# A change to a kernel

A Trainium2 kernel in raw Bass. Each change is traced through the code before it is run; then its result is given, and at the end why.

## The inputs

The reference program's inputs, by name, type and shape:

~~~text
L0_attn_x: float32 [8, 512, 128]
L0_ffn_weight: float32 [128, 128]
L1_attn_w_qkv: float32 [3072, 128]
L1_attn_w_out: float32 [128, 1024]
L1_attn_b_out: float32 [128]
L1_attn_ln_g: float32 [64]
L1_attn_ln_b: float32 [64]
L1_attn_w1: float32 [16, 64]
L1_attn_b1: float32 [16]
L1_attn_w2: float32 [1, 16]
L1_attn_b2: float32 [1]
L1_ffn_attn_norm_w: float32 [128]
L1_ffn_ffn_norm_w: float32 [128]
L1_ffn_wq: float32 [128, 128]
L1_ffn_wk: float32 [32, 128]
L1_ffn_wv: float32 [32, 128]
L1_ffn_wo: float32 [128, 128]
L1_ffn_gate_w: float32 [8, 128]
L1_ffn_expert_w: float32 [8, 128, 128]
~~~

## The kernel

This version passes the check below. Parts that the changes do not touch are left out, as marked.

~~~python
import concourse.bass as bass
from concourse import mybir
from contextlib import ExitStack
FP32 = mybir.dt.float32
BF16 = mybir.dt.bfloat16
ALU = mybir.AluOpType
ACT = mybir.ActivationFunctionType
AX = mybir.AxisListType
B, S, D = 8, 512, 128
R = 4
SEG = 64
TILES = B * R
CT = 8
CHUNKS = TILES // CT
DH, HEADS = 64, 16
PROJ = 16
TOP_K = 32
NSEL = 2 * TOP_K + 2
LOWEST = -3e38
HD4, KV4, NE = 8, 4, 8
KVD = KV4 * HD4
# ... lines 22 to 27 stand in the diff
RMS_EPS = 1e-6
LN_EPS = 1e-5
ROUND = 12582912.0
POS = 7.0
NEG = -8.0
def wait_alone(eng, sem, count, unit=1):
    if not isinstance(count, int):
        count = eng.to_reg(count)
        eng.wait_ge(sem, unit)
    eng.wait_ge(sem, count)
class Phase:
    def __init__(self, nc, ctx, tag=""):
        self.nc, self.ctx, self.tag, self.all_sems = nc, ctx, tag, []
    def sb(self, name, shape, dt=FP32):
        return self.ctx.enter_context(self.nc.sbuf_tensor(self.tag + name, shape, dt))
    def ps(self, name, shape, dt=FP32):
        return self.ctx.enter_context(self.nc.psum_tensor(self.tag + name, shape, dt))
    def sem(self, name):
        self.all_sems.append(self.nc.alloc_semaphore(name=self.tag + name))
        return self.all_sems[-1]
    def close(self):
        self.nc.clear_and_free_semaphores(self.all_sems)
        self.nc.all_engine_barrier()
    def sems(self, names):
        return {n: self.sem(n) for n in names.split()}
def dilated_and_ternary_phase(nc, top, dram):
    with ExitStack() as ctx:
        ph = Phase(nc, ctx, "a_")
        sm = ph.sems(
# ... lines 57 to 62 left out
        sm |= ph.sems("loaded_first loaded loaded_gate gate_zeroed zeroed ident_bf tern_abs tern_scale tern_steps tern_low tern_full "
                      "part1 rest1 part2 parts parts_psum parts_out mean_w mean_w_out eps")
        chunks = range(CHUNKS)
# ... lines 66 to 104 left out
        with nc.Block() as block:
            @block.sync
            def _(sp):
                for loads, sem in ((FIRST, "loaded_first"), (OTHERS, "loaded")):
                    for name, dst in loads:
                        sp.dma_start(dst[:], dram[name]).then_inc(sm[sem], 16)
                sp.wait_ge(sm["gate_zeroed"], 1)
                for name, dst in GATE:
                    sp.dma_start(dst, dram[name]).then_inc(sm["loaded_gate"], 16)
                for c in chunks:
                    sp.wait_ge(sm["s3_score"], done[c])
                    sp.dma_start(dram["scores"][:, 2 * S * c:2 * S * c + 2 * S]
                                 .rearrange("a (b p r) -> (a b) p r", b=2, r=R), score[c]).then_inc(score_kept, 16)
                sp.wait_ge(score_kept, 16 * CHUNKS)
            @block.vector
            def _(dve):
# ... lines 121 to 136 left out
                def ternary_weights():
# ... lines 138 to 155 left out
                    nc.vector.tensor_copy(part[:, 0, :], w[:, :]).then_inc(sm["part1"], 1)
                    dve.wait_ge(sm["part1"], 1)
                    nc.vector.tensor_tensor(rest[:, :], w[:, :], part[:, 0, :], ALU.subtract).then_inc(sm["rest1"], 1)
                    dve.wait_ge(sm["rest1"], 1)
                    nc.vector.tensor_copy(part[:, 1, :], rest[:, :]).then_inc(sm["part2"], 1)
                    dve.wait_ge(sm["part2"], 1)
                    nc.vector.tensor_tensor(part[:, 2, :], rest[:, :], part[:, 1, :], ALU.subtract)\
                        .then_inc(sm["parts"], 1)
                def other_weights():
                    dve.wait_ge(sm["loaded"], 16 * len(OTHERS))
                    nc.vector.tensor_reduce(
                        top.w_qmeanT[:, :], top.w_qkvT[:, 0:HEADS * DH].rearrange("p (h d) -> p d h", h=HEADS),
                        AX.X, ALU.add).then_inc(sm["mean_w"], 1)
                    nc.vector.tensor_copy(top.lower[:, :], top.lower_f[:, :])
                    nc.vector.tensor_copy(top.mask_bf[:, :], top.mask_f[:, :])
                    nc.vector.tensor_copy(top.batch_rows_bf[:, :, :], top.batch_rows[:, :, :])
                    nc.vector.tensor_scalar(top.qkv4T[:, :], top.qkv4T[:, :], top.norm_w[:, 0:1], None, ALU.mult)
                    nc.vector.tensor_scalar(top.gate_expT[:, :], top.gate_expT[:, :], top.norm_w[:, 1:2], None,
                                            ALU.mult)
                    dve.wait_ge(sm["mean_w"], 1)
                    nc.vector.tensor_scalar(top.w_qmeanT[:, :], top.w_qmeanT[:, :], 1.0 / HEADS, None, ALU.mult)\
                        .then_inc(sm["mean_w_out"], 1)
# ... lines 178 to 194 left out
                            expS[c][SEG * a:SEG * a + SEG, :, SEG * a:SEG * a + SEG], AX.X, ALU.add)
                    last.then_inc(sm["s1_sum"], 1)
                    dve.wait_ge(sm["s1_sum"], done[c])
                    nc.vector.scalar_tensor_tensor(out=tmp[c][:, :], in0=den[c][:, :], scalar=float(R * R),
                                                   in1=den[c][:, :], op0=ALU.mult, op1=ALU.mult)\
                        .then_inc(sm["s1_sq"], 1)
                for last_c, c in staggered:
                    if c is not None:
                        dve.wait_ge(sm["s1_O"], done[c])
                        stats(lambda t: PS[c][:, t, :], c, done[c], "s1_o")
                        dve.wait_ge(sm["s1_sq"], done[c])
                        nc.vector.scalar_tensor_tensor(out=tmp[c][:, :], in0=tmp[c][:, :], scalar=LN_EPS,
                                                       in1=mv[c][:, :, 1], op0=ALU.mult, op1=ALU.add)\
                            .then_inc(sm["s1_var"], 1)
                    if last_c is not None:
                        norm_scalars(last_c, done[last_c], "s1_o")
                for last_c, c in staggered:
                    if c is not None:
                        dve.wait_ge(sm["s1_x"], done[c])
                        stats(lambda t: X[c][:, t, :], c, done[c], "s2_")
                    if last_c is not None:
                        norm_scalars(last_c, done[last_c], "s2_")
# ... lines 217 to 222 stand in the diff
                                            apply_absolute_value=True).then_inc(sm["s2_absmax"], 1)
                    dve.wait_ge(sm["s2_absmax"], done[c])
                    nc.vector.tensor_scalar(sc[c][:, :], den[c][:, :], LN_EPS, 1.0 / POS, ALU.max, ALU.mult)\
                        .then_inc(sm["s2_scale"], 1)
                    dve.wait_ge(sm["s2_scale"], done[c])
                    nc.vector.reciprocal(den[c][:, :], sc[c][:, :]).then_inc(sm["s2_rscale"], 1)
                    dve.wait_ge(sm["s2_rscale"], done[c])
                    nc.vector.tensor_tensor(ratio[c][:, :, :], PS[c][:, :, :],
                                            den[c][:, :].rearrange("p (t o) -> p t o", o=1).broadcast_to([128, CT, D]),
                                            ALU.mult).then_inc(sm["s2_ratio"], 1)
                    dve.wait_ge(sm["s2_ratio"], done[c])
                    nc.vector.tensor_scalar(q[c][:, :, :], ratio[c][:, :, :], ROUND, ROUND,
                                            ALU.add, ALU.subtract).then_inc(sm["s2_q"], 1)
                for c in chunks:
                    dve.wait_ge(sm["s2_qT_psum"], done[c])
                    nc.vector.tensor_scalar(qT[c][:, :, :], PS[c][:, 0:CT // 2, :].bitcast(BF16), POS, NEG,
                                            ALU.min, ALU.max).then_inc(sm["s2_qT"], 1)
                    nc.vector.tensor_tensor(tmp[c][:, :], sc[c][:, :], sc[c][:, :], ALU.mult)\
                        .then_inc(sm["s2_sq"], 1)
                for last_c, c in staggered:
                    if c is not None:
                        dve.wait_ge(sm["s2_O"], done[c])
                        stats(lambda t: PS[c][:, t, :], c, done[c], "s2_o")
                        dve.wait_ge(sm["s2_sq"], done[c])
                        nc.vector.tensor_tensor(tmp[c][:, :], tmp[c][:, :], mv[c][:, :, 1], ALU.mult)\
                            .then_inc(sm["s2_var"], 1)
                    if last_c is not None:
                        dve.wait_ge(sm["s2_ostd"], done[last_c])
                        nc.vector.reciprocal(tmp[last_c][:, :], std[last_c][:, :]).then_inc(sm["s2_ors"], 1)
                        dve.wait_ge(sm["s2_ors"], done[last_c])
                        nc.vector.tensor_tensor(rs[last_c][:, :], tmp[last_c][:, :], sc[last_c][:, :], ALU.mult)\
                            .then_inc(sm["s2_ors2"], 1)
                        dve.wait_ge(sm["s2_ors2"], done[last_c])
# ... lines 256 to 262 stand in the diff
                        stats(lambda t: X[c][:, t, :], c, done[c], "s3_")
                    if last_c is not None:
                        norm_scalars(last_c, done[last_c], "s3_")
                for c in chunks:
                    dve.wait_ge(sm["s3_nT_psum"], done[c])
                    nc.vector.tensor_copy(nT[c][:, :, :], PS[c][:, :, :]).then_inc(sm["s3_nT"], 1)
                for last_c, c in staggered:
                    if c is not None:
                        dve.wait_ge(sm["s3_qm"], done[c])
                        stats(lambda t: PS[c][:, t, 0:DH], c, done[c], "s3_q")
                    if last_c is not None:
                        norm_scalars(last_c, done[last_c], "s3_q")
            @block.scalar
            def _(act):
                def normalise(dst, src, c, k):
                    for t in range(CT):
                        last = nc.scalar.activation(dst(t), src(t), ACT.Identity, bias=nb[c][:, t:t + 1],
                                                    scale=rs[c][:, t:t + 1])
                    return last
                def deviation(s, src, c, ready, eps=True):
                    act.wait_ge(sm[ready], done[c])
                    nc.scalar.activation(std[c][:, :], src(c), ACT.Sqrt,
# ... lines 285 to 296 left out
                for c in chunks:
                    act.wait_ge(sm["zeroed"], done[c])
# ... lines 299 to 353 left out
            def _(pool):
# ... lines 355 to 359 left out
                for c in chunks:
                    nc.gpsimd.memset(expS[c][:, :, :], 0.0).then_inc(sm["zeroed"], 1)
# ... lines 362 to 366 left out
            def _(pe):
# ... lines 368 to 373 left out
                pe.wait_ge(sm["parts"], 1)
# ... lines 375 to 434 left out
def gated_attention_phase(nc, top, dram):
    with ExitStack() as ctx:
        ph = Phase(nc, ctx, "b_")
        sm = ph.sems(
            "scores_in top8 replaced mask_row zeroed tok_psum tok mask_bf exp_gate gate_den gate rank_psum rank_sub "
            "rank rank_rows_psum rank_rows rank_wide selT plain sel gather_psum nonsel bars gathered "
            "qk_psum qk_out qk_out_a v_psum v_out c_psum c_out yuc_psum yu_copy yu dy "
            "dots_psum diag_d diag_a dmax dmax0 centred probs em dsum den rden probs_n blocks "
            "O_psum O_out Y_psum Y")
        NQ = TILES // 16
        SC = [ph.sb(f"SC{j}", [B, S]) for j in range(3)]
        top8 = ph.sb("top8", [B, 8])
        mask_row = ph.sb("mask_row", [B, S])
# ... lines 448 to 453 left out
        rank_rows = ph.sb("rank_rows", [B, S], BF16)
# ... lines 455 to 475 left out
        with nc.Block() as block:
            @block.sync
            def _(sp):
                sp.dma_start(SC[0][:, :], dram["scores"].rearrange("a (b s) -> (a b) s", b=B))\
                    .then_inc(sm["scores_in"], 16)
            @block.gpsimd
            def _(pool):
                nc.gpsimd.memset(SEL[:, :, NSEL - 1:NSEL], 1.0).then_inc(sm["zeroed"], 1)
                for Q in range(NQ):
                    nc.gpsimd.memset(PT[Q][:, :, :], 0.0).then_inc(sm["zeroed"], 1)
            @block.vector
            def _(dve):
# ... lines 488 to 538 left out
                nc.vector.tensor_scalar(means[:, 0, :], G[:, :, NSEL - 1], 1.0 / S, None, ALU.mult)
                nc.vector.tensor_scalar(means[:, 1, :], G[:, :, NSEL - 2], 1.0 / (S - TOP_K), None, ALU.mult)\
# ... lines 541 to 548 left out
                dve.wait_ge(sm["v_psum"], 1)
# ... lines 550 to 575 left out
                for Q in range(NQ):
# ... lines 577 to 579 left out
                    nc.vector.scalar_tensor_tensor(out=dsum[Q][:, :], in0=em[Q][:, :], scalar=float(S - TOP_K),
# ... lines 581 to 583 left out
                    nc.vector.reciprocal(dsum[Q][:, :], dsum[Q][:, :]).then_inc(sm["rden"], 1)
                    dve.wait_ge(sm["rden"], Q + 1)
# ... lines 586 to 588 left out
                    dve.wait_ge(sm["zeroed"], 1 + NQ)
# ... lines 590 to 620 left out
            def _(pe):
# ... lines 622 to 642 left out
                pe.wait_ge(sm["zeroed"], 1)
# ... lines 644 to 667 left out
                last.then_inc(sm["v_psum"], 1)
# ... lines 669 to 687 left out
                        at = place(h)
                        last = mm(dots[:, at // 4, 128 * (at % 4):128 * (at % 4) + 128],
                                  QK[rows, h // 2, 0, 128 * Q:128 * Q + 128], QK[rows, h // 2, 1, 128 * Q:128 * Q + 128])
                    last.then_inc(sm["dots_psum"], 1)
                for Q in range(NQ):
                    pe.wait_ge(sm["blocks"], Q + 1)
                    if Q:
                        pe.wait_ge(sm["O_out"], Q)
                    for h in range(HEADS):
                        rows = slice(DH * (h % 2), DH * (h % 2) + DH)
                        last = mm(P0[rows, h // 8, 128 * (h // 2 % 4):128 * (h // 2 % 4) + 128],
                                  V[:, Q, DH * h:DH * h + DH], PT[Q][:, place(h), :])
                    last.then_inc(sm["O_psum"], 1)
                    pe.wait_ge(sm["O_out"], Q + 1)
                    if Q:
                        pe.wait_ge(sm["Y"], Q)
                    for i in range(HEADS // 2):
                        mm(P0[:, 2, 0:D], OT[:, i, :], top.w_outT[:, i, :], i == 0, False)
                    mm(P0[:, 2, 0:D], top.batch_rows[:, Q, :], dY[:, :], False, True)
                    mm(P0[:, 2, D:2 * D], top.batch_rows[:, Q, :], yu[:, :]).then_inc(sm["Y_psum"], 1)
        ph.close()
def projection_phase(nc, top, dram):
# ... lines 710 to 716 stand in the diff
        y = [ph.sb(f"y{c}", [128, CT, D]) for c in two]
        aT = [ph.sb(f"aT{c}", [128, 2, S]) for c in two]
        Qp = [ph.sb(f"Qp{c}", [128, 3, 2, S], BF16) for c in two]
        Qr = [ph.sb(f"Qr{c}", [128, 2, S]) for c in two]
        Kp = [ph.sb(f"Kp{c}", [KVD, 3, 2, S], BF16) for c in two]
        Kr = [ph.sb(f"Kr{c}", [KVD, 2, S]) for c in two]
        st = [ph.sb(f"st{c}", [128, CT, 6]) for c in two]
        mv = [ph.sb(f"mv{c}", [128, CT, 2]) for c in two]
        std = [ph.sb(f"std{c}", [128, 2, CT]) for c in two]
        rs = [ph.sb(f"rs{c}", [128, 2, CT]) for c in two]
        nb = [ph.sb(f"nb{c}", [128, 2, CT]) for c in two]
        PA = [ph.ps(f"PA{c}", [128, CT, D]) for c in two]
        PB = [ph.ps(f"PB{c}", [128, CT, D]) for c in two]
        X, N4 = top.X, top.N4
        n_stored = [0, 0]
        STEPS = (("y", 0), ("y", 1), ("n", 0), ("n", 1), ("p", 0), ("p", 1), ("v", 0), ("y", 2), ("v", 1), ("y", 3),
                 ("n", 2), ("n", 3), ("p", 2), ("p", 3), ("v", 2), ("v", 3))
        with nc.Block() as block:
            @block.sync
            def _(sp):
                for k in range(CHUNKS):
# ... lines 738 to 745 stand in the diff
                            sp.dma_start(dram["k_store"](entry, slot, n),
                                         Kp[c][:, kpart:kpart + 1, b, :].broadcast_to([KVD, n, S]))\
                                .then_inc(stored[c], 16)
                            n_stored[c] += 2
                for c in two:
                    sp.wait_ge(stored[c], 16 * n_stored[c])
            @block.gpsimd
            def _(pool):
# ... lines 754 to 759 stand in the diff
                        tiles = slice(CT * k, CT * k + CT)
                        pool.wait_ge(sm["y"], k + 1)
                        nc.gpsimd.tensor_tensor(X[:, tiles, :], X[:, tiles, :], y[c][:, :, :], ALU.add)\
                            .then_inc(sm["x"], 1)
                    if step == "p":
                        for dst, src, s1, s2 in ((Kp, Kr, "k2", "k3"), (Qp, Qr, "q2", "q3")):
# ... lines 766 to 771 stand in the diff
                    for t in range(CT):
                        last = nc.vector.bn_stats(st[c][:, t, :], src(t))
                    last.then_inc(sm[s + "stats"], 1)
                    dve.wait_ge(sm[s + "stats"], k + 1)
                    for t in range(CT):
                        last = nc.vector.bn_aggr(mv[c][:, t, :], st[c][:, t, :])
                    last.then_inc(sm[s + "mv"], 1)
                def chunk_y(k):
                    c = k % 2
                    dve.wait_ge(sm["y_psum"], k + 1)
                    stats(lambda t: PA[c][:, t, :], c, k, "y_")
                    dve.wait_ge(sm["y_std"], k + 1)
                    nc.vector.reciprocal(rs[c][:, 0, :], std[c][:, 0, :]).then_inc(sm["y_rstd"], 1)
                    dve.wait_ge(sm["y_rstd"], k + 1)
                    dve.wait_ge(sm["y_mv"], k + 1)
                    nc.vector.scalar_tensor_tensor(out=nb[c][:, 0, :], in0=mv[c][:, :, 0], scalar=-1.0,
                                                   in1=rs[c][:, 0, :], op0=ALU.mult, op1=ALU.mult)\
                        .then_inc(sm["y_norm"], 1)
                def chunk_n(k):
                    c = k % 2
                    tiles = slice(CT * k, CT * k + CT)
                    dve.wait_ge(sm["x"], k + 1)
# ... lines 794 to 811 left out
                def chunk_p(k):
                    c = k % 2
                    dve.wait_ge(sm["k1"], k + 1)
                    nc.vector.tensor_tensor(Kr[c][:, :, :], PA[c][0:KVD, :, :].rearrange("p (b n) t -> p b (n t)", b=2),
                                            Kp[c][:, 0, :, :], ALU.subtract).then_inc(sm["kr"], 1)
                    dve.wait_ge(sm["q1"], k + 1)
                    nc.vector.tensor_tensor(Qr[c][:, :, :], PB[c][:, :, :].rearrange("p (b n) t -> p b (n t)", b=2),
                                            Qp[c][:, 0, :, :], ALU.subtract).then_inc(sm["qr"], 1)
                def chunk_v(k):
                    c = k % 2
                    dve.wait_ge(sm["v_psum"], k + 1)
                    if k == 0:
                        dve.wait_ge(sm["zeroed"], 2)
                    nc.vector.tensor_copy(top.V4[:, CT * k:CT * k + CT, :, 0:HD4],
                                          PB[c][:, 0:2, :].rearrange("p a (t g d) -> p (a t) g d", t=4, g=KV4))\
                        .then_inc(sm["v_ready"], 1)
# ... lines 828 to 837 left out
            def _(act):
                for step, k in STEPS:
# ... lines 840 to 857 left out
                    if step == "p":
                        kp = PA[c][0:KVD, :, :].rearrange("p (b n) t -> p b (n t)", b=2)
                        qp = PB[c][:, :, :].rearrange("p (b n) t -> p b (n t)", b=2)
                        for part, rest, ps, s0, s1, sr, s2 in ((Kp, Kr, kp, "k_psum", "k1", "kr", "k2"),
                                                               (Qp, Qr, qp, "q_psum", "q1", "qr", "q2")):
# ... lines 863 to 866 left out
                        for part, rest, sr, s2 in ((Kp, Kr, "kr", "k2"), (Qp, Qr, "qr", "q2")):
# ... lines 868 to 870 left out
            def _(pe):
                def mm(out, lhsT, rhs, start=True, stop=True):
                    return nc.tensor.matmul(out, lhsT, rhs, start=start, stop=stop)
                for step, k in STEPS:
                    c = k % 2
                    if step == "y":
                        if k >= 2:
                            pe.wait_ge(sm["kr"], k - 1)
# ... lines 879 to 885 left out
                    if step == "n":
                        pe.wait_ge(sm["a"], k + 1)
                        for t in range(CT):
                            last = nc.tensor.transpose(PA[c][:, t, :], a[c][:, t, :], top.ident[:, :])
                        last.then_inc(sm["aT_psum"], 1)
                    if step == "p":
                        pe.wait_ge(sm["aT"], k + 1)
                        if k >= 2:
                            pe.wait_ge(sm["v_ready"], k - 1)
                        for b in range(2):
                            last = mm(PA[c][0:KVD, R * b:R * b + R, :], top.wk4T[:, :], aT[c][:, b, :])
                        last.then_inc(sm["k_psum"], 1)
                        for b in range(2):
                            last = mm(PB[c][:, R * b:R * b + R, :], top.wq4T[:, :], aT[c][:, b, :])
                        last.then_inc(sm["q_psum"], 1)
                    if step == "v":
                        pe.wait_ge(sm["qr"], k + 1)
                        for t in range(CT):
                            last = mm(PB[c][:, t // 4, KVD * (t % 4):KVD * (t % 4) + KVD],
                                      aT[c][:, t // 4, 128 * (t % 4):128 * (t % 4) + 128], top.wv4T[:, :])
                        last.then_inc(sm["v_psum"], 1)
        ph.close()
# ... lines 908 to 921 stand in the diff
        m3 = [ph.sb(f"m3{c}", [128, QT, 3, HEADS], BF16) for c in two]
        mT = [ph.sb(f"mT{c}", [3 * HEADS, S], BF16) for c in two]
        P = [ph.sb(f"P{k}", [128, 2, PAIRW]) for k in range(4)]
        OT = [ph.sb(f"OT{k}", [128, S]) for k in two]
        rden = ph.sb("rden", [128, QT, 2, 2])
        pS = [ph.ps(f"pS{k}", [128, 512]) for k in two]
        pT = [ph.ps(f"pT{k}", [128, 2, 512]) for k in two]
        pO = ph.ps("pO", [128, S])
# ... lines 930 to 936 stand in the diff
        def wait(eng, sem, value):
            if not isinstance(value, int) or value > 0:
                eng.wait_ge(sem, value)
        def steps(eng, step):
            step(0, 0, True)
            with eng.Fori(0, B // 2 - 1) as i:
                step(2 * i + 1, i, True)
                step(2 * i + 2, i + 1, True)
            step(B - 1, B // 2 - 1, False)
        def fills(pair):
            places = [2 * (pair + LEAD) + j for j in two]
            return [(1 + k // HEADS, k % HEADS, f) for k in places for f in range(3)]
        def others(n, m, c, ahead):
            return (n + 1, m + c, 1 - c) if ahead == 1 else (n + 2, m + 1, c)
        def turn(pair, unit, at):
            g, off = divmod(3 * (pair - 2) + unit - 1 - at, 6)
            return None if off else (0 if g >= 0 else 1, g % NG)
        def turns(n, pair, unit, at):
            got = turn(pair, unit, at)
            ended = isinstance(n, int) and n == B
            if got is None or (got[0] == 0 and ended) or (got[0] == 1 and isinstance(n, int) and n == 0):
                return []
# ... lines 959 to 969 left out
        with nc.Block() as block:
            @block.sync
            def _(sp):
                def load_stack(b, c, u):
                    for a in two:
                        rows = slice(ROWS * a, ROWS * a + ROWS)
                        sp.dma_start(Qs[c][rows, 4 * u:4 * u + 4, :], dram["q_load"](b, 8 * a + 4 * u, 4))\
                            .then_inc(stacks[c][u], 16)
                        sp.dma_start(Ks[c][rows, 2 * a + u:2 * a + u + 1, :], dram["k_load"](b, 2 * a + u, 1))\
                            .then_inc(stacks[c][u], 16)
                def load_v(b, c):
                    sp.dma_start(V[c][:, :, :, :], top.V4[:, bass.ds(b * QT, QT), :, :]).then_inc(v_in[c], 16)
                def max_rows(n, m, c):
                    sp.wait_ge(sm["mT"], n + 1)
                    sp.dma_start(dram["m_store"](c), mT[c][:, :]).then_inc(rows_stored[c], 16)
                    sp.wait_ge(rows_stored[c], 16 * m + 16)
                    for a in two:
                        at = ALL_ROWS + 3 * a
                        sp.dma_start(Qs[c][at:at + 3, :, :], dram["m_load"](c, a))\
                            .then_inc(rows_in[c], 16)
                def step(n, m, more):
                    c = par(n)
                    if more:
                        wait(sp, sm["PV"], n * NG)
                        load_v(n + 1, 1 - c)
                        if not (isinstance(n, int) and n + 2 > B):
                            sp.wait_ge(sm["ST"], n * NT + NT // 2)
                            load_stack(n + 2, c, 0)
# ... lines 998 to 1004 stand in the diff
                load_v(0, 0)
                max_rows(0, 0, 0)
                steps(sp, step)
                for a in two:
                    sp.wait_ge(stacks[0][a], 64 * (B // 2 + 1))
            @block.gpsimd
            def _(pool):
                def step(n, m, more):
                    par(n)
                    for pair in range(HEADS // 2):
                        for unit in range(3):
                            wait_alone(pool, sm["P"], n * NT + 3 * pair + unit + 1)
                            for at in ((P_AT[0],), (P_AT[1],), P_AT[2:])[unit]:
                                view = P[pair % 4][:, :, at:at + 128]
                                last = nc.gpsimd.affine_select(out=view, in_=view, compare_op=ALU.is_ge, fill=0.0,
# ... lines 1020 to 1039 stand in the diff
                def maxima(n, c, some):
                    for k, f in some:
                        h, fill = ORDER[k], 3 * k + f
                        dve.wait_ge(sm["S"], n * NS + fill + 1)
                        src = pS[fill % 2]
                        if f < 2:
                            last = nc.vector.reduce_max(mx[c][:, 3 - f, h:h + 1], src[:, 0:512 - 128 * f], AX.X)
                        else:
                            nc.vector.reduce_max(mx[c][:, 1, h:h + 1], src[:, 0:256], AX.X)
                            last = nc.vector.reduce_max(mx[c][:, 0, h:h + 1], src[:, 256:384], AX.X)
                        last.then_inc(sm["S_max"], 1)
                def split(n, c):
                    dve.wait_ge(sm["S_max"], n * NS + NS)
                    nc.vector.tensor_scalar(m3[c][:, :, 0, :], mx[c][:, :, :], -1.0, None, ALU.mult)\
                        .then_inc(sm["part1"], 1)
                    dve.wait_ge(sm["part1"], n + 1)
                    nc.vector.scalar_tensor_tensor(out=rest[c][:, 0, :, :], in0=mx[c][:, :, :], scalar=-1.0,
                                                   in1=m3[c][:, :, 0, :], op0=ALU.mult, op1=ALU.subtract)\
                        .then_inc(sm["rest1"], 1)
                    dve.wait_ge(sm["rest1"], n + 1)
                    nc.vector.tensor_copy(m3[c][:, :, 1, :], rest[c][:, 0, :, :]).then_inc(sm["part2"], 1)
                    dve.wait_ge(sm["part2"], n + 1)
                    nc.vector.tensor_tensor(m3[c][:, :, 2, :], rest[c][:, 0, :, :], m3[c][:, :, 1, :], ALU.subtract)\
                        .then_inc(sm["parts"], 1)
                def divide(n, g):
                    dve.wait_ge(sm["O_T"], n * NG + g + 1)
                    o = pM[:, :].rearrange("p (q i a d) -> p q i a d", q=QT, i=2, a=2)
                    nc.vector.reciprocal(rden[:, :, :, :], o[:, :, :, :, HD4]).then_inc(sm["rden"], 1)
                    dve.wait_ge(sm["rden"], n * NG + g + 1)
                    for i in two:
                        at = HD4 * (2 * g + i)
                        last = nc.vector.tensor_tensor(
                            top.O4[:, bass.ds(n * QT, QT), :].rearrange("p q (a x) -> p q a x", a=2)
                            [:, :, :, at:at + HD4], o[:, :, i, :, 0:HD4],
                            rden[:, :, i, :].rearrange("p q (a o) -> p q a o", o=1)
                            .broadcast_to([128, QT, 2, HD4]), ALU.mult)
                    last.then_inc(sm["O_tok"], 1)
# ... lines 1077 to 1096 left out
            def _(act):
                def rows(n, c):
                    act.wait_ge(sm["mT_psum"], n + 1)
                    nc.scalar.activation(mT[c][:, :], pM[0:3 * HEADS, 0:S // 2].bitcast(BF16), ACT.Copy)\
                        .then_inc(sm["mT"], 1)
                def evacuate(n, g):
                    act.wait_ge(sm["PV"], n * NG + g + 1)
                    wait(act, sm["O_T"], n * NG + g - 1)
                    nc.scalar.activation(OT[g % 2][:, :], pO[:, :], ACT.Copy).then_inc(sm["O_sb"], 1)
                def step(n, m, more):
                    c = par(n)
                    for pair in range(HEADS // 2):
                        for unit in range(3):
                            act.wait_ge(sm["ST"], n * NT + 3 * pair + unit + 1)
                            if unit == 0:
                                wait(act, sm["PV"], n * NG + pair // 2 - 1)
                            w = 512 if unit == 0 else 384
                            nc.scalar.activation(P[pair % 4][:, :, P_AT[unit]:P_AT[unit] + w],
                                                 pT[(3 * pair + unit) % 2][:, :, 0:w], ACT.Exp,
                                                 scale=float(HD4) ** -0.5).then_inc(sm["P"], 1)
# ... lines 1117 to 1120 left out
                rows(0, 0)
                steps(act, step)
                for pair, unit in LAST_TURNS:
                    for b, g, _ in turns(B, pair, unit, 3):
                        evacuate(b, g)
            @block.tensor
            def _(pe):
                def mm(out, lhsT, rhs, start=True, stop=True):
                    return nc.tensor.matmul(out, lhsT, rhs, start=start, stop=stop)
                def first(n, m, c, some):
                    for k, f in some:
                        h, i = ORDER[k], ORDER[k] % 8
                        if k % 8 == 0 and f == 0:
                            pe.wait_ge(stacks[c][k // 8], 64 * m + 64)
                        wait(pe, sm["S_max"], n * NS + 3 * k + f - 1)
                        dst = pS[(3 * k + f) % 2]
                        for q, at in ((3, 0),) if f == 0 else ((2, 0),) if f == 1 else ((1, 0), (0, 256)):
                            w = 128 * q + 128
                            mm(dst[:, at:at + w], Qs[c][0:ALL_ROWS, i, 128 * q:128 * q + 128],
                               Ks[c][0:ALL_ROWS, h // 4, 0:w], True, False)
                            last = mm(dst[:, at + w - 128:at + w], top.ident_bf[:, :], top.mask_bf[:, :],
                                      False, True)
# ... lines 1143 to 1149 stand in the diff
                    for j in two:
                        for kt, at in ((0, 0),) if unit == 0 else ((1, 0),) if unit == 1 else ((2, 0), (3, 256)):
                            w = S - 128 * kt
                            last = mm(dst[:, j, at:at + w], Ks[c][0:WITH_MAX, 2 * j + pair // 4,
                                                                  128 * kt:128 * kt + 128],
                                      Qs[c][0:WITH_MAX, pair, 128 * kt:S])
                    last.then_inc(sm["ST"], 1)
                def values(n, m, c, g, kt):
                    if kt == 0:
                        if g == 0:
                            pe.wait_ge(v_in[c], 16 * m + 16)
                        pe.wait_ge(sm["masked"], n * NT + 6 * g + 6)
                        wait(pe, sm["O_sb"], n * NG + g)
                    w = S - 128 * kt
                    for j in range(4):
                        last = mm(pO[32 * j:32 * j + 32, 128 * kt:S], V[c][:, kt, 2 * (j % 2) + g // 2, :],
                                  P[(2 * g + j // 2) % 4][:, j % 2, P_AT[kt]:P_AT[kt] + w], kt == 0, kt == QT - 1)
                    if kt == QT - 1:
                        last.then_inc(sm["PV"], 1)
                def outputs(n, m, c, pair, unit, more):
                    for kt in range(QT):
                        for b, g, back in turns(n, pair, unit, kt):
# ... lines 1172 to 1174 left out
                def by_token(n, g, more=False):
                    pe.wait_ge(sm["O_sb"], n * NG + g + 1)
                    wait(pe, sm["O_tok"], n * NG + g)
                    if more and g == 1:
                        pe.wait_ge(sm["mT"], n + 2)
# ... lines 1180 to 1182 left out
                    last.then_inc(sm["O_T"], 1)
                def rows(n, c):
                    if not (isinstance(n, int) and n == 0):
                        wait_alone(pe, sm["O_tok"], (n - 1) * NG + 1)
                    wait_alone(pe, sm["parts"], n + 1)
# ... lines 1188 to 1190 left out
                    last.then_inc(sm["mT_psum"], 1)
# ... lines 1192 to 1209 left out
def experts_phase(nc, top, dram, out):
    with ExitStack() as ctx:
        ph = Phase(nc, ctx, "e_")
        sm = ph.sems("oT_psum oT proj h sq rms rrms hT_psum hT logits best index diff ediff wden w1 w2 picks pick1 "
                     "comb0 comb0b comb scale exp_psum scaled_d scaled_a halved summed total stats mv std rstd y out "
                     "stored")
        chunks = range(CHUNKS)
        two = range(2)
        small = lambda name, *shape, dt=FP32: [ph.sb(f"{name}{c}", [128, *shape], dt) for c in chunks]
        oT = small("oT", 2, S)
# ... lines 1220 to 1242 left out
        with nc.Block() as block:
            @block.sync
            def _(sp):
                for c in chunks:
                    sp.wait_ge(sm["out"], c + 1)
                    sp.dma_start(out[:, CT * c:CT * c + CT, :], moe[c][:, :, :]).then_inc(sm["stored"], 16)
                sp.wait_ge(sm["stored"], 16 * CHUNKS)
            @block.gpsimd
            def _(pool):
# ... lines 1252 to 1261 left out
                finish(CHUNKS - 1)
# ... lines 1263 to 1433 left out
                for u in TURNS:
                    if 0 <= u < TILES:
                        if u >= 2:
                            pe.wait_ge(sm["scaled_a" if u % 2 else "scaled_d"], u // 2)
                        for a in two:
                            last = mm(PE_[u % 2][:, 4 * a:4 * a + 4, :], tokens(u // CT, u % CT),
                                      top.gate_expT[:, NE + 512 * a:NE + 512 * a + 512])
                        last.then_inc(sm["exp_psum"], 1)
                    for step, c in due(u, PE_STEPS):
                        if step == "attention_by_channel":
                            attention_by_channel(c)
                        if step == "project":
                            project(c)
                        if step == "h_by_channel":
                            h_by_channel(c)
                        if step == "gate":
                            gate(c)
        ph.close()
def sandwich(nc, dram, out):
    with ExitStack() as ctx:
        top = Phase(nc, ctx)
        top.X = top.sb("X", [128, TILES, D])
# ... lines 1456 to 1461 stand in the diff
        top.eps = top.sb("eps", [128, 1])
        top.eps_rms = top.sb("eps_rms", [128, 1])
        top.hadamard = top.sb("hadamard", [128, D])
        top.ternT = top.sb("ternT", [128, 3, D], BF16)
        top.w_qmeanT = top.sb("w_qmeanT", [128, DH])
        top.ln_gb = top.sb("ln_gb", [2 * DH, 2])
        top.w1T = top.sb("w1T", [2 * DH, 2 * PROJ])
        top.b1 = top.sb("b1", [2 * PROJ, 1])
        top.w2T = top.sb("w2T", [2 * PROJ, 2])
        top.b2 = top.sb("b2", [2, 1])
        top.w_qkvT = top.sb("w_qkvT", [128, 3 * HEADS * DH])
        top.w_outT = top.sb("w_outT", [128, HEADS // 2, D])
        top.b_out = top.sb("b_out", [B, D])
        top.iota = top.sb("iota", [128, TOP_K + 1])
        top.iota_col = top.sb("iota_col", [128, 1])
        top.batch_rows = top.sb("batch_rows", [B, 2, 128])
        top.batch_rows_bf = top.sb("batch_rows_bf", [B, 2, 128], BF16)
        top.first_row = top.sb("first_row", [128, 128])
        top.lower_f = top.sb("lower_f", [128, 128])
        top.lower = top.sb("lower", [128, 128], BF16)
        top.ones_bf = top.sb("ones_bf", [128, 128], BF16)
        top.selT = [top.sb(f"selT{Q}", [128, S]) for Q in range(2)]
        top.Y = [top.sb(f"Y{Q}", [128, D]) for Q in range(2)]
        top.yU = [top.sb(f"yU{Q}", [128, D]) for Q in range(2)]
        top.qkv4T = top.sb("qkv4T", [128, D + 2 * KVD])
        top.wq4T, top.wk4T, top.wv4T = (top.qkv4T[:, 0:D], top.qkv4T[:, D:D + KVD], top.qkv4T[:, D + KVD:D + 2 * KVD])
        top.wo4T = top.sb("wo4T", [128, D])
        top.gate_expT = top.sb("gate_expT", [128, NE + NE * D])
        top.norm_w = top.sb("norm_w", [128, 2])
        top.mask_f = top.sb("mask_f", [128, 128])
        top.mask_bf = top.sb("mask_bf", [128, 128], BF16)
# ... lines 1493 to 1497 left out
def kernel(**inputs):
# ... lines 1499 to 1507 left out
    by_channel = lambda w: w.reshape(-1, HD4, D).transpose(1, 0, 2).reshape(-1, D)
    col = lambda v: np.ascontiguousarray(v.reshape(-1, 1))
    arrays = {
# ... lines 1511 to 1530 left out
        "lower": np.triu(np.ones((128, 128), np.float32), 1),
# ... lines 1532 to 1538 left out
    dram["scores"] = nc.dram_tensor("scores", (1, B * S), FP32, kind="Internal").ap()
    q_stack = nc.dram_tensor("q_stack", (B + 1, SLOTS, HD4, HEADS, S), BF16, kind="Internal").ap()
    k_stack = nc.dram_tensor("k_stack", (B + 1, SLOTS, HD4, KV4, S), BF16, kind="Internal").ap()
    m_rows = nc.dram_tensor("m_rows", (2, 3, 2, HEADS // 2, S), BF16, kind="Internal").ap()
# ... lines 1543 to 1553 left out
    return got.reshape(128, B, R, D).transpose(1, 0, 2, 3).reshape(B, S, D)
~~~

## The check

Each version is built for the chip and then run in the instruction-level simulator with its race detector on. The run must end, and the outputs must be finite and agree with the reference within bounds. A version can fail by a data race, a semaphore race, a deadlock, NaN or inf, wrong values, a read of memory that it has not written, or a refusal by the build. The simulator fills memory that was never written with NaN and refuses most reads of bytes that still belong to an earlier tile.

## Change 1, to the kernel above

~~~diff
--- before.py
+++ after.py
@@ -22,6 +22,7 @@
 VW = 32
 QT = S // 128
 SLOTS = 6
+ALL_ROWS = 2 * SLOTS * HD4
 PAIRS = ((0, 3, 0, 0), (3, 2, 0, 1), (5, 1, 0, 2))
 PAIRW = 512 + 384 + 256 + 128
 LEAD = 3
@@ -217,6 +218,7 @@
                 for c in chunks:
                     dve.wait_ge(sm["s2_nT_psum"], done[c])
                     nc.vector.tensor_copy(nT[c][:, :, :], PS[c][:, :, :]).then_inc(sm["s2_nT"], 1)
+                other_weights()
                 for c in chunks:
                     dve.wait_ge(sm["s2_xh"], done[c])
                     nc.vector.tensor_reduce(den[c][:, :], PS[c][:, :, :], AX.X, ALU.max,
@@ -256,7 +258,6 @@
                         nc.vector.scalar_tensor_tensor(out=nb[last_c][:, :], in0=mv[last_c][:, :, 0], scalar=-1.0,
                                                        in1=rs[last_c][:, :], op0=ALU.mult, op1=ALU.mult)\
                             .then_inc(sm["s2_onorm"], 1)
-                other_weights()
                 for last_c, c in staggered:
                     if c is not None:
                         dve.wait_ge(sm["s2_x"], done[c])
@@ -710,7 +711,7 @@
     with ExitStack() as ctx:
         ph = Phase(nc, ctx, "c_")
         sm = ph.sems("y_psum y_stats y_mv y_std y_rstd y_norm y x stats mv var2 std rstd norm nb2 a n4 aT_psum aT "
-                     "q_psum k_psum v_psum q1 k1 qr kr q2 k2 q3 k3 v_ready zeroed")
+                     "ones ones_from max_ones q_psum k_psum v_psum q1 k1 qr kr q2 k2 q3 k3 v_ready zeroed")
         stored = [ph.sem(f"stored{c}") for c in range(2)]
         two = range(2)
         a = [ph.sb(f"a{c}", [128, CT, D]) for c in two]
@@ -738,8 +739,7 @@
                     c = k % 2
                     sp.wait_ge(sm["q3"], k + 1)
                     sp.wait_ge(sm["k3"], k + 1)
-                    for b in (0, 1, 1) if k == CHUNKS - 1 else (0, 1):
-                        entry = 2 * k + b + (1 if n_stored[c] == 12 * (k // 2) + 12 else 0)
+                    for entry, b in [(2 * k, 0), (2 * k + 1, 1)] + [(B, 1)] * (k == CHUNKS - 2):
                         for slot, n, qpart, kpart in PAIRS:
                             sp.dma_start(dram["q_store"](entry, slot, n), Qp[c][:, qpart:qpart + n, b, :])\
                                 .then_inc(stored[c], 16)
@@ -754,6 +754,24 @@
                 nc.gpsimd.memset(top.V4[:, :, :, HD4:VW], 0.0).then_inc(sm["zeroed"], 1)
                 pool.wait_ge(sm["zeroed"], 1)
                 nc.gpsimd.memset(top.V4[:, :, :, HD4:HD4 + 1], 1.0).then_inc(sm["zeroed"], 1)
+                def key_stacks():
+                    for c in two:
+                        pool.wait_ge(sm["zeroed"], 2 + c)
+                        nc.gpsimd.memset(top.Ks[c][0:ALL_ROWS, :, :], 0.0).then_inc(sm["zeroed"], 1)
+                        pool.wait_ge(sm["zeroed"], 3 + c)
+                        nc.gpsimd.memset(top.Ks[c][ALL_ROWS:128, :, :], 1.0).then_inc(sm["ones"], 1)
+                    for c in two:
+                        pool.wait_ge(sm["ones"], c + 1)
+                        for a in two:
+                            view = top.Ks[c][ALL_ROWS:128, 2 * a:2 * a + 2, :]
+                            nc.gpsimd.affine_select(out=view, in_=view, compare_op=ALU.is_ge, fill=0.0, base=-3 * a,
+                                                    pattern=[[0, 2], [0, S]], channel_multiplier=1)\
+                                .then_inc(sm["ones_from"], 1)
+                            pool.wait_ge(sm["ones_from"], 2 * c + a + 1)
+                            nc.gpsimd.affine_select(out=view, in_=view, compare_op=ALU.is_ge, fill=0.0, base=3 * a + 2,
+                                                    pattern=[[0, 2], [0, S]], channel_multiplier=-1)\
+                                .then_inc(sm["max_ones"], 1)
+                    pool.wait_ge(sm["max_ones"], 4)
                 for step, k in STEPS:
                     c = k % 2
                     if step == "y":
@@ -766,6 +784,8 @@
                             pool.wait_ge(sm[s1], k + 1)
                             nc.gpsimd.tensor_tensor(dst[c][:, 2, :, :], src[c][:, :, :], dst[c][:, 1, :, :],
                                                     ALU.subtract).then_inc(sm[s2], 1)
+                    if step == "y" and k == CHUNKS - 1:
+                        key_stacks()
             @block.vector
             def _(dve):
                 def stats(src, c, k, s):
@@ -908,14 +928,14 @@
 def causal_attention_phase(nc, top, dram):
     with ExitStack() as ctx:
         ph = Phase(nc, ctx, "d_")
-        sm = ph.sems("zeros ones ones_from max_ones S S_max part1 rest1 part2 rest2 parts mT_psum mT ST P masked PV O_sb O_T rden O_tok")
+        sm = ph.sems("S S_max part1 rest1 part2 rest2 parts mT_psum mT ST P masked PV O_sb O_T rden O_tok")
         two = range(2)
         stacks = [[ph.sem(f"stacks{c}{a}") for a in two] for c in two]
         v_in = [ph.sem(f"v_in{c}") for c in two]
         rows_stored = [ph.sem(f"rows_stored{c}") for c in two]
         rows_in = [ph.sem(f"rows_in{c}") for c in two]
         Qs = [ph.sb(f"Qs{c}", [128, HEADS // 2, S], BF16) for c in two]
-        Ks = [ph.sb(f"Ks{c}", [128, KV4, S], BF16) for c in two]
+        Ks = top.Ks
         V = [ph.sb(f"V{c}", [128, QT, KV4, VW]) for c in two]
         mx = [ph.sb(f"mx{c}", [128, QT, HEADS]) for c in two]
         rest = [ph.sb(f"rest{c}", [128, 2, QT, HEADS]) for c in two]
@@ -930,7 +950,6 @@
         pM = ph.ps("pM", [128, S])
         NS, NT, NG = 3 * HEADS, 3 * HEADS // 2, KV4
         ROWS = SLOTS * HD4
-        ALL_ROWS = 2 * ROWS
         WITH_MAX = ALL_ROWS + 6
         ORDER = [8 * a + i for i in range(HEADS // 2) for a in two]
         P_AT = (0, 512, 896, 1152)
@@ -998,7 +1017,6 @@
                         max_rows(n + 1, m if c == 0 else m + 1, 1 - c)
                         sp.wait_ge(sm["ST"], n * NT + NT)
                         load_stack(n + 2, c, 1)
-                sp.wait_ge(sm["zeros"], 2)
                 for b in two:
                     for u in two:
                         load_stack(b, b, u)
@@ -1020,20 +1038,6 @@
                                                                base=0, pattern=[[0, 2], [1, 128]],
                                                                channel_multiplier=-1)
                             last.then_inc(sm["masked"], 1)
-                for c in two:
-                    nc.gpsimd.memset(Ks[c][0:ALL_ROWS, :, :], 0.0).then_inc(sm["zeros"], 1)
-                    nc.gpsimd.memset(Ks[c][ALL_ROWS:128, :, :], 1.0).then_inc(sm["ones"], 1)
-                for c in two:
-                    pool.wait_ge(sm["ones"], c + 1)
-                    for a in two:
-                        view = Ks[c][ALL_ROWS:128, 2 * a:2 * a + 2, :]
-                        nc.gpsimd.affine_select(out=view, in_=view, compare_op=ALU.is_ge, fill=0.0, base=-3 * a,
-                                                pattern=[[0, 2], [0, S]], channel_multiplier=1)\
-                            .then_inc(sm["ones_from"], 1)
-                        pool.wait_ge(sm["ones_from"], 2 * c + a + 1)
-                        nc.gpsimd.affine_select(out=view, in_=view, compare_op=ALU.is_ge, fill=0.0, base=3 * a + 2,
-                                                pattern=[[0, 2], [0, S]], channel_multiplier=-1)\
-                            .then_inc(sm["max_ones"], 1)
                 steps(pool, step)
             @block.vector
             def _(dve):
@@ -1143,7 +1147,6 @@
                         last.then_inc(sm["S"], 1)
                 def second(n, m, c, pair, unit):
                     if pair == 0 and unit == 0:
-                        pe.wait_ge(sm["max_ones"], 4)
                         pe.wait_ge(rows_in[c], 32 * m + 32)
                     wait(pe, sm["P"], n * NT + 3 * pair + unit - 1)
                     dst = pT[(3 * pair + unit) % 2]
@@ -1456,6 +1459,7 @@
         top.N3 = top.sb("N3", [128, TILES, D])
         top.N4 = top.N3
         top.V4 = top.sb("V4", [128, TILES, KV4, VW])
+        top.Ks = [top.sb(f"Ks{c}", [128, KV4, S], BF16) for c in range(2)]
         top.O4 = top.sb("O4", [128, TILES, D])
         top.ident = top.sb("ident", [128, 128])
         top.ident_bf = top.sb("ident_bf", [128, 128], BF16)
~~~

### Trace

1. Hunks in the diff's order.
- Module constant `ALL_ROWS = 2 * SLOTS * HD4`.
- Phase a: `other_weights()` moves up on the vector queue, from after the `s2_onorm` loop to after the `s2_nT` copies.
- Phase c: semaphores `ones ones_from max_ones` are added.
- Phase c, sync: the store loop's entries change; touches `q_stack`, `k_stack`, `stored`, `n_stored`.
- Phase c, pool: new `key_stacks()` writes `top.Ks` and raises `zeroed`, `ones`, `ones_from`, `max_ones`; called after step ("y", 3).
- Phase d: four semaphores go, `Ks = top.Ks`, the local `ALL_ROWS` goes, the waits on `zeros` and `max_ones` go, the pool initialisation goes.
- sandwich: `top.Ks`, two [128, 4, 512] BF16.

2. `ALL_ROWS`. 2 * 6 * 8 = 96, equal to the old `2 * ROWS` with ROWS = 48. `HD4` and `SLOTS` are assigned above it. In phase d, `WITH_MAX = ALL_ROWS + 6` = 102 and `at = ALL_ROWS + 3 * a` = 96, 99 resolve to the module name. Same numbers.

3. Moved `other_weights()`. Could its new place block or read early? Its first line is `dve.wait_ge(sm["loaded"], 16 * len(OTHERS))`. SP issues all FIRST and OTHERS loads before its first wait, `sp.wait_ge(sm["gate_zeroed"], 1)`, so these increments depend on nothing the vector engine does later. The full total is awaited, so no partial DMA count is trusted. No deadlock.
Could a write in it disturb the code it now precedes? It writes `w_qmeanT`, `lower`, `mask_bf`, `batch_rows_bf`, `qkv4T`, `gate_expT`. The vector lines it jumps over use `den`, `sc`, `ratio`, `q`, `qT`, `tmp`, `st`, `mv`, `std`, `rs`, `nb`, `PS`: disjoint. Its one internal dependency, `w_qmeanT` sum then scale, is held by `dve.wait_ge(sm["mean_w"], 1)`; by the Trainium skill (VectorE) the pipeline drain does not make same-engine reads safe. `mean_w_out` merely comes earlier. Semaphore counts for `s2_*` use `done[c]` and are untouched, so nothing shifts. The PE's consumer of `mean_w_out` is in left-out lines, but an earlier increment cannot starve it.

4. Store loop. CHUNKS = 32 / 8 = 4. Old: k = 0..2 stored entries 2k, 2k+1; k = 3 stored 6, 7, 8, the last from b = 1. New trips:
- k = 0: (0,0), (1,1). k = 1: (2,0), (3,1).
- k = 2: (4,0), (5,1), (8,1), so entry 8 is a copy of batch 5.
- k = 3: (6,0), (7,1).
Entries 0 to 8 are each written once. Each trip of `PAIRS` adds 2, 6 per entry: `n_stored` ends at [12 + 18, 24] = [30, 24] instead of [24, 30]. The final `sp.wait_ge(stored[c], 16 * n_stored[c])` gives 480 and 384, matching the increments issued.
Does any buffer reuse count on the extra store? c = 0 is used by k = 0 and 2; the extra six DMAs belong to k = 2, its last use, so a reuse before k = 2 still concerns only the 12 stores of k = 0. The scalar lines 863–866 that could wait on `stored` are left out; the first-use count is the same in either version.

5. Entry 8 now holds batch 5 instead of batch 7: is its value consumed? Phase d steps: step(0), the loop's steps 1 to 6, then step(7, 3, False). `load_stack(n + 2, c, u)` in step n = 6 loads entry 8 into c = 0. After that step, step 7 has c = 1 and its `more` is False, so no maxima or scores of batch 8 are due; the only visible use is the drain `sp.wait_ge(stacks[0][a], 64 * (B // 2 + 1))` = 320, for loads 0, 2, 4, 6, 8 at 64 each. A dummy whose only need is to be written, and `[(B, 1)] * (k == CHUNKS - 2)` writes it. The k-side load likewise reads only slots that `PAIRS` covers: 0–2, 3–4, 5.

6. `key_stacks()` values. Pool before it: V4 memset gives `zeroed` 1, wait 1, next memset 2.
- c = 0: wait `zeroed` >= 2, zero rows 0–95, `zeroed` 3; wait 3; ones in rows 96–127, `ones` 1.
- c = 1: wait 3, zero, `zeroed` 4; wait 4; `ones` 2.
- Selects: (c,a) = (0,0): `ones` >= 1, `ones_from` 1, wait 1, `max_ones` 1. (0,1): wait 2. (1,0): wait 3. (1,1): wait 4, `max_ones` 4, final wait 4.
The second select of each view rewrites what the first wrote, and the `ones_from` wait stands between them. The views for a = 0 and 1 take groups 0–1 and 2–3, disjoint.

7. Does the raised `zeroed` confuse `dve.wait_ge(sm["zeroed"], 2)` in `chunk_v(0)`? Increments 3 and 4 cannot be issued until `pool.wait_ge(sm["zeroed"], 2 + c)` passes, so value 2 can only mean both V4 memsets finished. The wait stays unambiguous. For `ones`, both increments come from pool; the second memset starts only after `zeroed` 4. Could it finish before the first and satisfy `ones` >= 1? The Trainium skill calls the GpSimd queue strict FIFO per core, with completion needing all eight cores; an instruction's output on its partitions follows in that order, and between the two ones-memsets a whole 96-row memset on other cores must complete. Even a wrong satisfaction would be harmless to data: core 6 and 7 execute their own partitions' memset before their own select. The detector sees one engine raising the semaphore in program order. This closes.

8. Operands. memset and `affine_select` are SBUF only, on partitions 0–95 and 96–127, so GpSimd's PSUM ban is not touched. Pattern [[0,2],[0,S]] matches a view of [32, 2, 512]. Kept rows p: p - 3a >= 0 and 3a + 2 - p >= 0, so rows 96–98 for a = 0 and 99–101 for a = 1, where `m_load` places the maxima. Inside the function `a` and `c` are locals, so the phase's list `a` is not disturbed.

9. Position. The pool loop reaches ("y", 3), adds X and raises `x`, then runs `key_stacks()`, whose waits are all on pool's own instructions, then serves ("p", 2) and ("p", 3). No cycle.

10. Removed waits. `zeros` >= 2 ordered the zeroing before `load_stack`; `max_ones` >= 4 ordered the ones before `second`. Pool waits `max_ones` 4 and `zeroed` 4 in phase c, and `ph.close()` ends in `all_engine_barrier()`, before any phase d DMA. The loads overwrite rows 0–47 of groups 0–1 and 48–95 of groups 2–3; the other blocks keep zeros, and rows 96–101 are never loaded. No printed line of phase d names `zeros`, `ones` or `max_ones` any more. Every new increment is awaited before the clear.

11. Space. `top.Ks` adds 2 * 4096 = 8192 B per partition to phases a, b, c, e; phase d is even. The printed top tiles total about 106 KiB: 73,728 B for X, N3, V4, Ks, O4, about 34,900 B for the rest. Phase c adds about 65 KiB (a, y, aT, Qr, Kr 8 KiB each; Qp, Kp 12 KiB each; about 1 KiB small), about 171 KiB of some 208 KiB. Phases a, b and e have allocations left out, so no total can be formed there.

12. Weighing. No race, lost wait or wrong index was found. The riskiest new access is the phase d DMA into `top.Ks` without its old `zeros` wait; the pool's `max_ones` wait plus the barrier in `close()` closes it. What remains open is space in phases a, b, e. The forecast is that the version passes.

Verdict before the run: it passes the check (chance of passing: 88 in 100).

### Result

The version passed the check.

## Why change 1 passed

A near version failed with a data race:

~~~text
RaceCondition: Serialization hazard (Pool instruction with Q7 core 6 writing SBUF partitions 96-111 then Pool instruction with Q7 core 0 writing SBUF partitions 96-111): the earlier instruction is Pool instruction #27 and engine Pool is only synchronized with Pool instructions through #26 when the current instruction issues; two Q7 cores both reading, or both writing, the same 16 SBUF partitions at the same time can corrupt data and hang the Pool engine (seen on trn2 hardware). Make the Pool engine wait for the earlier instruction's completion before it issues the current one.
Earlier instruction:
[cut]
~~~

From that version to this one:

~~~diff
--- before.py
+++ after.py
@@ -755,18 +755,22 @@
                 pool.wait_ge(sm["zeroed"], 1)
                 nc.gpsimd.memset(top.V4[:, :, :, HD4:HD4 + 1], 1.0).then_inc(sm["zeroed"], 1)
-                for c in two:
-                    nc.gpsimd.memset(top.Ks[c][0:ALL_ROWS, :, :], 0.0).then_inc(sm["zeroed"], 1)
-                    nc.gpsimd.memset(top.Ks[c][ALL_ROWS:128, :, :], 1.0).then_inc(sm["ones"], 1)
-                for c in two:
-                    pool.wait_ge(sm["ones"], c + 1)
-                    for a in two:
-                        view = top.Ks[c][ALL_ROWS:128, 2 * a:2 * a + 2, :]
-                        nc.gpsimd.affine_select(out=view, in_=view, compare_op=ALU.is_ge, fill=0.0, base=-3 * a,
-                                                pattern=[[0, 2], [0, S]], channel_multiplier=1)\
-                            .then_inc(sm["ones_from"], 1)
-                        pool.wait_ge(sm["ones_from"], 2 * c + a + 1)
-                        nc.gpsimd.affine_select(out=view, in_=view, compare_op=ALU.is_ge, fill=0.0, base=3 * a + 2,
-                                                pattern=[[0, 2], [0, S]], channel_multiplier=-1)\
-                            .then_inc(sm["max_ones"], 1)
+                def key_stacks():
+                    for c in two:
+                        pool.wait_ge(sm["zeroed"], 2 + c)
+                        nc.gpsimd.memset(top.Ks[c][0:ALL_ROWS, :, :], 0.0).then_inc(sm["zeroed"], 1)
+                        pool.wait_ge(sm["zeroed"], 3 + c)
+                        nc.gpsimd.memset(top.Ks[c][ALL_ROWS:128, :, :], 1.0).then_inc(sm["ones"], 1)
+                    for c in two:
+                        pool.wait_ge(sm["ones"], c + 1)
+                        for a in two:
+                            view = top.Ks[c][ALL_ROWS:128, 2 * a:2 * a + 2, :]
+                            nc.gpsimd.affine_select(out=view, in_=view, compare_op=ALU.is_ge, fill=0.0, base=-3 * a,
+                                                    pattern=[[0, 2], [0, S]], channel_multiplier=1)\
+                                .then_inc(sm["ones_from"], 1)
+                            pool.wait_ge(sm["ones_from"], 2 * c + a + 1)
+                            nc.gpsimd.affine_select(out=view, in_=view, compare_op=ALU.is_ge, fill=0.0, base=3 * a + 2,
+                                                    pattern=[[0, 2], [0, S]], channel_multiplier=-1)\
+                                .then_inc(sm["max_ones"], 1)
+                    pool.wait_ge(sm["max_ones"], 4)
                 for step, k in STEPS:
                     c = k % 2
@@ -781,4 +785,6 @@
                             nc.gpsimd.tensor_tensor(dst[c][:, 2, :, :], src[c][:, :, :], dst[c][:, 1, :, :],
                                                     ALU.subtract).then_inc(sm[s2], 1)
+                    if step == "y" and k == CHUNKS - 1:
+                        key_stacks()
             @block.vector
             def _(dve):
~~~

Cores are counted from the operand's start partition, so a full-height tile gives 96-111 to core 6, while `top.Ks[c][ALL_ROWS:128, :, :]` gives them to core 0.

In the near version the last wait before the stacks was `pool.wait_ge(sm["zeroed"], 1)`, so the V4 memset to 1.0 was not awaited. That memset is likely #27, and the ones-memset of `top.Ks[0]` likely the later instruction; the 96-row memset between them has no core 6. The tensors differ; the partitions coincide.

Here the add into `X` stands just before `key_stacks()`. It is full-height too, and `pool.wait_ge(sm["zeroed"], 2 + c)` does not cover it. The line that holds is `pool.wait_ge(sm["zeroed"], 3 + c)`: it awaits the 96-row memset issued after the add. GpSimd is FIFO per core and an instruction completes only when all eight cores are done (skill page), so the add is done as well. On the way out, `pool.wait_ge(sm["max_ones"], 4)` separates core 0's selects from the next full-height subtract.

In the kernel before the change, the same unguarded memsets followed the barrier in `close()`, and PE's `max_ones` wait covered the exit through `ST` and `P`.

On a chip. No chip run of this version is shown, and a pass in the simulator leaves that open.

The trace in hindsight. The forecast was right, but the deciding hazard was never examined. Step 6 counted the waits correctly without saying what `3 + c` is for.

Step 7 is false in "core 6 and 7 execute their own partitions' memset": that operand starts at partition 96 and has 32 rows, so cores 0 and 1 execute it. It is also false in "a whole 96-row memset on other cores": that memset uses cores 0 to 5, which include 0 and 1.

Step 5 is wrong in "the only visible use is the drain". With `LEAD = 3`, `fills` gives pairs 5 to 7 the places 16 to 21, which it marks as ahead 2, and `others` turns that into batch n + 2. The calls stand in left-out lines, but by these helpers step 6 already starts the first scores and maxima of batch 8 from entry 8. Step 7 is the last step, so no output needs them, and a copy of batch 5 serves.

Step 12 ranked the lost `zeros` wait as riskiest; its closing by `max_ones` and the barrier is sound, yet the core overlap was the nearer danger.

Recounted and right: 480 and 384 in step 4, 320 in step 5, about 171 KiB in step 11. Steps 3, 4 and 11 left doubts on left-out lines; the pass settles them for the check.

To carry over. When Pool work on a slice starting at a nonzero partition is moved beside full-height Pool work, map each operand's cores from its start partition, and check that Pool awaits the earlier instruction wherever two cores meet on 16 partitions, even in different tensors.
